# A change to a kernel

A Trainium2 kernel in raw Bass. Each change is traced through the code before it is run; then its result is given, and at the end why.

## The inputs

From the reference program:

~~~python
kernel_name = 'mk_conv_attn_hybrid_d2_conv_nchw384_r4_64b4a9'
~~~

The reference program's inputs, by name, type and shape:

~~~text
x: float32 [32, 96, 28, 28]
L0_conv_gate_w: float32 [96, 4]
L0_conv_gate_b: float32 [4]
L0_conv_w1: float32 [4, 96, 96]
L0_conv_b1: float32 [4, 96]
L0_conv_w2: float32 [4, 96, 96]
L0_conv_b2: float32 [4, 96]
L1_attn_qkv_w: float32 [96, 288]
L1_attn_qkv_b: float32 [288]
L1_attn_proj_w: float32 [96, 96]
L1_attn_proj_b: float32 [96]
L1_attn_lambda_k1: float32 [12, 8]
L1_attn_lambda_v1: float32 [12, 8]
L1_attn_lambda_k2: float32 [12, 8]
L1_attn_lambda_v2: float32 [12, 8]
L1_ffn_W1: float32 [384, 96]
L1_ffn_b1: float32 [384]
L1_ffn_W2: float32 [96, 384]
L1_ffn_b2: float32 [96]
~~~

## The kernel

This version passes the check below. Parts that the changes do not touch are left out, as marked.

~~~python
from contextlib import ExitStack
import numpy as np
import concourse.bass as bass
from concourse import mybir
ALU = mybir.AluOpType
ACT = mybir.ActivationFunctionType
AX = mybir.AxisListType
F32 = mybir.dt.float32
F16 = mybir.dt.float16
BF16 = mybir.dt.bfloat16
I32 = mybir.dt.int32
P = 128
BATCH, C, HW = 32, 96, 784
HALF = HW // 2
TOK = 112
CHUNKS = HW // TOK
CH_A = 4
E = 4
HID = E * C
TILES = HID // P
HEADS, HD = 12, 8
GN_GROUPS = 32
# ... lines 23 to 34 stand in the diff
W1_GS = HID // QGROUPS
W2_GS = C // QGROUPS
# ... lines 37 to 39 left out
GN_EPS = 1e-5
# ... lines 41 to 43 left out
F32_EXPONENT = 0x7F800000
W1_TINY = 1e-30
# ... lines 46 to 52 stand in the diff
    row = np.arange(C)
    same_head = row[:, None] // HD == row[None, :] // HD
# ... lines 55 to 62 left out
    for n in range(PARTS):
        for e in range(E):
            k[n * E + e, K_EXPERT + TILES * E + e] = 1.0
# ... lines 66 to 78 stand in the diff
            k[row, K_SEL + 2 + e] = 1.0
    return k
def wait_count(eng, sem, count):
    if isinstance(count, int) and count <= 0:
        return
    eng.wait_ge(sem, count)
def wait_apart(eng, sem, count, passed):
    eng.wait_ge(sem, count)
    eng.sem_inc(passed, 1)
def build(nc, x, gate_w, gate_b, w1, b1, w2, b2, qkv_w, qkv_b, proj_w, proj_b,
          lk1, lv1, lk2, lv2, W1, fb1, W2, fb2, consts, out):
    with ExitStack() as ctx:
        def sb(name, shape, dt=F32):
            return ctx.enter_context(nc.sbuf_tensor(name, shape, dt))
        def sem(name):
            return ctx.enter_context(nc.semaphore(name))
        ctx.enter_context(nc.allow_non_contiguous_dma(reason="small parameter columns"))
        ctx.enter_context(nc.allow_low_precision(reason="float32 carried as exact parts"))
        S = [ctx.enter_context(nc.psum_tensor(f"slot{k}", [P, 2, 512], F32)) for k in range(4)]
# ... lines 98 to 105 left out
        con = sb("con", [P, K_END])
# ... lines 107 to 120 left out
        differ = sb("differ", [1, 1], mybir.dt.int32)
        ones_b = sb("ones_b", [P, TOK], BF16)
        ones_f = sb("ones_f", [P, P])
        gw = sb("gw", [C, E])
# ... lines 125 to 146 left out
        pow_half = sb("pow_half", [P, CHUNKS])
        big = sb("big", [C + PARTS, BATCH, 2, HW], F16)
        x_all = big[0:C, :, :, :].rearrange("p b s n -> p (b s n)").bitcast(F32).rearrange(
            "p (b n) -> p b n", n=HW)
        y2_all = x_all
        stage = sb("stage", [P, 8 * HW])
        gn_scale = sb("gn_scale", [C, BATCH])
        gn_shift = sb("gn_shift", [C, BATCH])
        w0 = sb("w0", [TOK, BATCH * CHUNKS])
        ymax = sb("ymax", [P, QIMAGES * TILES])
        y2max = sb("y2max", [C, QIMAGES])
# ... lines 158 to 175 stand in the diff
        flags = sb("flags", [P, 2, E])
        flag_tmp = sb("flag_tmp", [P, 2, TILES + 1, E])
        row_flag = sb("row_flag", [P, 2, TILES + 1])
        differ_f = sb("differ_f", [1, 1])
# ... lines 180 to 223 left out
        gate_params = sem("gate_params")
        x_loaded = [sem(f"x_loaded{r}") for r in range(2)]
        ones_ready = sem("ones_ready")
        bigones_ready = sem("bigones_ready")
        setup_T = sem("setup_T")
        setup_dve = sem("setup_dve")
# ... lines 230 to 235 stand in the diff
        wmean_sum = sem("wmean_sum")
        wmean_ready = sem("wmean_ready")
        signs_ready = sem("signs_ready")
        parts_split = sem("parts_split")
# ... lines 240 to 246 stand in the diff
        gn_group = sem("gn_group")
        gn_sq_ready = sem("gn_sq_ready")
        gn_between = sem("gn_between")
        gn_var_ready = sem("gn_var_ready")
        gn_rstd = sem("gn_rstd")
        gn_coef = sem("gn_coef")
        gates_done = sem("gates_done")
        lbias_sum = sem("lbias_sum")
        lbias_ready = sem("lbias_ready")
        lrow_ready = sem("lrow_ready")
        diff_ready = sem("diff_ready")
        geq_ready = sem("geq_ready")
        rank_ready = sem("rank_ready")
        seen_ready = sem("seen_ready")
# ... lines 261 to 270 left out
        xn_lo_ready = sem("xn_lo_ready")
        w1_scaled = sem("w1_scaled")
        z_ready = sem("z_ready")
        h_ready = sem("h_ready")
# ... lines 275 to 334 left out
        x_bcn = x.rearrange("b c h w -> b c (h w)")
        out_bcn = out.rearrange("b c h w -> b c (h w)")
        FIRST, LAST = 4, BATCH
# ... lines 338 to 353 stand in the diff
                i = 2 * m + r
                if load:
                    wait_count(sp, yx_ready, i + 1)
                    sp.dma_start(xs[r][:, :], x_bcn[i + 2]).then_inc(xs_loaded[r], 16)
                if not isinstance(i, int) or i >= 2:
                    sp.wait_ge(t2T_evac, i - 1)
                    sp.dma_start(out_bcn[i - 2], t2T[r][:, :]).then_inc(t2T_stored[r], 16)
# ... lines 361 to 394 left out
            for j in range(QB):
                sp.wait_ge(tail_ready, j + 1)
                sp.dma_start(out_bcn[QIMAGES - QB + j], t2_tail[:, j, :]).then_inc(tail_stored[j % 2], 16)
            for r in range(2):
                sp.wait_ge(tail_stored[r], 16 * (QB // 2))
                sp.wait_ge(o_stored[r], 16 * FINISHED)
        @block.gpsimd
        def _(pool):
            nc.gpsimd.memset(ones_b[:, :], 1.0).then_inc(ones_ready, 1)
            nc.gpsimd.memset(ones_f[:, :], 1.0).then_inc(ones_ready, 1)
            nc.gpsimd.memset(minus_one[:, :], -1.0).then_inc(ones_ready, 1)
# ... lines 406 to 420 stand in the diff
                ins.then_inc(pool_step, 1)
                pool.wait_ge(pool_step, steps[0])
            def bf16_parts(dst, src, rows, width, masks):
# ... lines 424 to 428 left out
                then(nc.gpsimd.tensor_scalar(c, h, masks[:, 1:2], None, ALU.mult))
                then(nc.gpsimd.tensor_tensor(b, b, c, ALU.subtract))
# ... lines 431 to 437 stand in the diff
            gn_power(4)
            rows = slice(0, B_ROWS)
            bf16_parts(b2_parts[:, :], b2r[:, :], rows, C, con[rows, K_PART:K_PART + 2])
            for u in range(5, UNITS):
                gn_power(u)
            def rstd(n, b):
                pool.wait_ge(ln_mean[n], b + 1)
                nc.gpsimd.tensor_tensor(ln_ve[n][:, :], ln_mv[n][:, :, 1], ln_eps[:, :],
                                        ALU.add).then_inc(ln_var[n], 1)
                pool.wait_ge(ln_var[n], b + 1)
                nc.gpsimd.tensor_tensor(ln_rs[n][:, :], ln_ve[n][:, :], pow_half[0:TOK, 0:CHUNKS],
                                        ALU.pow).then_inc(ln_rstd[n], 1)
            def xn_rest(r, i):
                pool.wait_ge(xn_hi_ready, i + 1)
                nc.gpsimd.tensor_tensor(xn_lo[r][:, :], xn[r][:, :], xn_hi[r][:, :],
                                        ALU.subtract).then_inc(xn_lo_ready, 1)
            def step(m, r, next_=True):
                i = 2 * m + r
                if next_:
                    xn_rest(1 - r, i + 1)
                rstd(0, i)
                if not isinstance(i, int) or 0 < i <= QIMAGES:
                    rstd(1, i - 1)
# ... lines 461 to 469 left out
        def _(act):
# ... lines 471 to 491 left out
            act.wait_ge(*CONSTS_SET)
            act.dma_start(projb[0:1, :], proj_b.rearrange("(a n) -> a n", a=1)).then_inc(projb_loaded, 16)
            def squares(u):
# ... lines 495 to 541 stand in the diff
                    wait_count(act, z_ready, 3 * (i - 1))
                    wait_count(act, xn_lo_ready, i - 1)
                else:
                    wait_apart(act, z_ready, 3 * (i - 1), act_passed)
                    wait_apart(act, xn_lo_ready, i - 1, act_passed)
                nc.scalar.activation(xn[r][:, :], xs[r][:, :], ACT.Identity, scale=gn_scale[:, bass.ds(i, 1)],
                                     bias=gn_shift[:, bass.ds(i, 1)]).then_inc(xn_ready, 1)
                wait_apart(act, xn_ready, i + 1, act_passed)
                nc.scalar.copy(xn_hi[r][:, :], xn[r][:, :]).then_inc(xn_hi_ready, 1)
# ... lines 551 to 553 left out
            def step(m, r, experts=True, attend=True, out_=True, ffn=True, next_=True, between=False):
                i = 2 * m + r
                one, other = one_other(r)
                def relu(t):
                    act.wait_ge(z_ready, 3 * i + t + 1)
                    nc.scalar.activation(hT[:, t, :].rearrange("p (a n) -> p a n", a=2),
                                         halves((0, one, 2)[t], P),
                                         ACT.Relu, scale=w1_unit[:, t:t + 1],
                                         bias=b1c[:, t:t + 1]).then_inc(h_ready, 1)
                def exp_kv(q, k, j0, n):
                    act.wait_ge(kv_ready, 2 * (i - 1) + q + 1)
                    nc.scalar.activation(ekv[:, j0:j0 + n, :], chunks(k, n, 256, 2 * C), ACT.Exp,
                                         bias=minus_one[:, :]).then_inc(e_ready, 1)
                if experts:
                    relu(0)
                    relu(1)
                    relu(2)
                if attend:
                    act.wait_ge(x1T_ready, i)
                    nc.scalar.copy(*channels(xh1T[0:C, :], 0)).then_inc(xh1T_ready, 1)
                if out_:
                    act.wait_ge(t2p_ready, i - 1)
                    wait_count(act, t2T_stored[r], 16 * (m - 1))
                    nc.scalar.copy(*channels(t2T[r][:, :], one)).then_inc(t2T_evac, 1)
                if attend:
                    exp_kv(0, other, 0, CH_A)
                    exp_kv(1, 0, CH_A, CHUNKS - CH_A)
                if out_ and ffn:
                    wait_apart(act, x2p_ready, i - 1, act_passed)
                    nc.scalar.copy(*channels(big[0:C, i - 2, 0, :], other)).then_inc(hi_ready, 1)
                if experts and next_:
                    norm_image(m + r, 1 - r, i + 1)
                if between:
                    gate_exps(0)
                    act.wait_ge(signs_ready, 1)
                    nc.scalar.copy(W2last[:, :], W2b[:, TILES - 1, :])
                    gate_exps(1)
                if attend:
                    act.wait_ge(stp_ready, i)
                    nc.scalar.copy(St[:, :], S[one][0:C, 1, 0:C + 1]).then_inc(st_ready, 1)
# ... lines 594 to 600 stand in the diff
                for r in range(2):
                    step(m, r)
            step(LAST // 2 - 1, 0)
            step(LAST // 2 - 1, 1, next_=False)
            step(LAST // 2, 0, experts=False, ffn=False)
            def gelu_tile(g, b, t):
                wait_count(act, parts_ready, 3 * b + t - 2)
                wait_apart(act, y1_ready, 3 * b + t + 1, act_passed)
                nc.scalar.activation(gel[:, t, :].rearrange("p (a n) -> p a n", a=2), halves(t, P),
                                     ACT.Gelu, scale=s1[:, bass.ds(g, 1)]).then_inc(gelu_ready, 1)
            def gelu_hi(b, t, r):
                wait_apart(act, gelu_ready, 3 * b + t + 1, act_passed)
                if t == 0:
                    wait_count(act, y2_ready, b - 1)
                    if not isinstance(b, int):
                        act.sem_inc(act_passed, 1)
# ... lines 617 to 644 left out
        def _(pe):
            mm = nc.tensor.matmul
            def tr(o, i, start=True):
                rows = i.shape[0]
                return mm(o, i, ident[0:rows, 0:rows], start=start, stop=True, is_transpose=True,
                          skip_group_check=True)
            def group_stats(u):
                pe.wait_ge(gn_mv_ready, u + 1)
                mm(S[0][0:C, u % 2, 16:16 + UNIT], con[0:C, K_OWN:K_OWN + C], gn_mv[:, u % 2, :, 0],
                   start=True, stop=True, skip_group_check=True)
                mm(S[0][0:C, u % 2, 0:2 * UNIT], con[0:C, K_GROUP:K_GROUP + C],
                   gn_mv[:, u % 2, :, :].rearrange("p j k -> p (j k)"),
                   start=True, stop=False, skip_group_check=True).then_inc(gn_group, 1)
            def group_between(u):
# ... lines 659 to 719 stand in the diff
                tr(S[2][:, 1, t * C:(t + 1) * C],
                   w2_raw[:, :, :].rearrange("p e d -> p (e d)")[:, t * P:(t + 1) * P])
            tr(S[2][0:C, 1, HID:HID + C + 1], qkvw[:, 0:C])
            for t in range(TILES):
                tr(S[3][0:C, 0, t * P:(t + 1) * P], W1_raw[:, t, :])
            for t in range(TILES):
                tr(S[3][:, 1, t * C:(t + 1) * C], W2_raw[:, t * P:(t + 1) * P])
# ... lines 727 to 760 stand in the diff
                    for h in range(2):
                        ins = mm(S[k][:, h, 0:HALF], w[:, rows], x_part[:, h * HALF:(h + 1) * HALF],
                                 start=n == 0, stop=n == 2, skip_group_check=True)
                ins.then_inc(z_ready, 1)
            def to_channels(k, src, done):
                for j in range(CHUNKS):
                    ins = tr(flat(k)[0:C, j * P:j * P + TOK], src[:, j, :], start=j % CH_A == 0)
                ins.then_inc(done, 1)
# ... lines 769 to 790 left out
            def presences():
                pe.wait_ge(present_ready, 1)
                mm(S[3][:, 1, 0:2 * E], ones_f[0:ROWS, :], seen_e[:, :, :].rearrange("p k e -> p (k e)"),
                   start=True, stop=True, skip_group_check=True).then_inc(counts_ready, 1)
                pe.wait_ge(fold_in, 1)
                pe.wait_ge(parts_split, 2)
# ... lines 797 to 803 stand in the diff
            def y1_max_spread():
                pe.wait_ge(gdiag_ready, 1)
                mm(S[2][:, 1, 0:QGROUPS], ones_f[0:QGROUPS, :], gdiag[:, :], start=True, stop=True).then_inc(gbc, 1)
            def step(m, r, experts=True, attend=True, out_=True, ffn=True, scales=False):
                nonlocal mixed
                i = 2 * m + r
                one, other = one_other(r)
                def kv(q, k, j0, n):
                    for j in range(n):
# ... lines 813 to 819 stand in the diff
                    hidden(0, 0, r)
                    wait_count(pe, ymax_done, 3 * (i - 3) + 2)
                    if isinstance(i, int) and i == 1:
# ... lines 823 to 830 stand in the diff
                    pe.wait_ge(xh1_ready, i)
                    if not experts:
                        pe.wait_ge(ymax_done, 3 * QIMAGES)
                    to_channels(0, xh1, x1T_ready)
                if experts:
                    pe.wait_ge(h_ready, 3 * i + 2)
                if out_:
                    pe.wait_ge(t2_ready, i - 1)
                    to_channels(one, t2, t2p_ready)
# ... lines 840 to 846 stand in the diff
                    wait_count(pe, t2_ready, i - 1)
# ... lines 848 to 860 left out
                if experts:
                    mix(1, 2, r, True, CH_A + 1, CHUNKS - CH_A - 1).then_inc(yx_ready, 1)
                    if attend:
# ... lines 864 to 869 stand in the diff
                        pe.wait_ge(t1_ready, i + 1)
                if attend:
# ... lines 872 to 906 left out
            mixed = None
# ... lines 908 to 941 left out
            def group_scale_2(g):
                pe.wait_ge(g2one_ready, g + 1)
                mm(S[3][0:C, 1, 400:401], ones_f[0:1, 0:C], g2one[:, :], start=True, stop=True,
                   skip_group_check=True).then_inc(g2bc, 1)
# ... lines 946 to 967 left out
        def _(dve):
            V = nc.vector
            links = [0]
            def link(ins):
# ... lines 972 to 1033 stand in the diff
                ins.then_inc(w0_step, 1)
                dve.wait_ge(w0_step, w_links[0])
# ... lines 1036 to 1041 left out
            def first_weights(g):
# ... lines 1043 to 1050 left out
                wlink(V.tensor_tensor(gm[:, 2, :], gm[:, 2, :], gm[:, 3, :], ALU.max))
                wlink(V.tensor_tensor(gm[:, 2, :], gm[:, 2, :], gm[:, 4, :], ALU.subtract))
# ... lines 1053 to 1064 stand in the diff
            link(V.tensor_scalar(w1_unit[:, :].bitcast(I32), w1_max[:, :].bitcast(I32), F32_EXPONENT, None,
                                 ALU.bitwise_and))
            link(V.reciprocal(w1_inv[:, :], w1_unit[:, :]))
            V.tensor_tensor(w1_raw[:, :, :], w1_raw[:, :, :],
                            w1_inv[:, :].rearrange("p (t a) -> p t a", a=1).to_broadcast([P, TILES, C]),
                            ALU.mult).then_inc(w1_scaled, 1)
            V.tensor_tensor(lam_e[:, 2:4], lam[:, 0:4:2], lam[:, 1:4:2], ALU.mult).then_inc(lam_prod, 1)
# ... lines 1072 to 1077 left out
            V.tensor_copy(w2T[:, :, :], S[2][:, 1, 0:TILES * C].rearrange("p (t c) -> p t c", c=C)).then_inc(setup_copied, 1)
            V.tensor_reduce(wsum[0:C, 0, :], S[3][0:C, 0, 0:QGROUPS * W1_GS].rearrange("p (g n) -> p g n", n=W1_GS),
                            AX.X, ALU.add)
            V.tensor_reduce(wsum[:, 1, :], S[3][:, 1, 0:TILES * C].rearrange("p (t c) -> p t c", c=C)[
# ... lines 1082 to 1110 stand in the diff
            dve.wait_ge(counts_ready, 1)
            link(V.tensor_scalar(flags[:, :, :].rearrange("p k e -> p (k e)"), S[3][:, 1, 0:2 * E], 1.0, None, ALU.min))
            link(V.tensor_tensor(flags[:, 0, :], flags[:, 0, :], flags[:, 1, :], ALU.subtract))
            expert = con[:, K_EXPERT:K_EXPERT + (TILES + 1) * E].rearrange("p (t e) -> p t e", e=E)
            for v in range(2):
                fl = flags[:, v, :].rearrange("p (a e) -> p a e", a=1).to_broadcast([P, TILES + 1, E])
                ins = V.tensor_tensor(flag_tmp[:, v, :, :], expert, fl, ALU.mult)
# ... lines 1118 to 1124 stand in the diff
                                None, ALU.mult)
                return V.tensor_tensor(w2s[:, v, :, :], w2T[:, :, :],
# ... lines 1127 to 1132 left out
            dve.wait_ge(w0_ready, 1)
            first_weights_in(1)
            dve.wait_ge(conv_ready, 1)
            mixed = dve.value_load(differ[0:1, 0:1], min_val=0, max_val=1)
            def mask_a(i, k):
                dve.wait_ge(a_ready, i)
                V.tensor_tensor(Am[:, :], S[k][0:C, 0, 0:C], gauss[:, :], ALU.mult).then_inc(am_ready, 1)
# ... lines 1140 to 1172 left out
            def step(m, r, experts=True, attend=True, out_=True, ffn=True, scales=False):
                i = 2 * m + r
                a, f = i - 1, i - 2
                one, other = one_other(r)
# ... lines 1177 to 1337 left out
~~~

## The check

Each version is built for the chip and then run in the instruction-level simulator with its race detector on. The run must end, and the outputs must be finite and agree with the reference within bounds. A version can fail by a data race, a semaphore race, a deadlock, NaN or inf, wrong values, a read of memory that it has not written, or a refusal by the build. The simulator fills memory that was never written with NaN and refuses most reads of bytes that still belong to an earlier tile. The race detector takes semaphore waits and drains, with what follows from them, as order. Queue order serves between TensorE's matmuls and transposes, except in the row-tile case below; on another engine it does not order a compute instruction's write after an earlier compute instruction's read, whatever the distance. It also counts as data races, when nothing orders them, two engines on one PSUM bank and 32-partition quadrant, reads included; two matmuls from different row tiles of one tiling mode into one bank and quadrant; and two Pool instructions in which different Q7 cores both read or both write the same 16 partitions, the cores being counted from each operand's start partition. A wait on an engine's compute instruction covers its earlier compute instructions. Most reads of SBUF or PSUM bytes last written under another tensor's name are refused, padding included.

## Change 1, to the kernel above

~~~diff
--- before.py
+++ after.py
@@ -23,12 +23,16 @@
 GN_C = C // GN_GROUPS
 UNIT = 4
 UNITS = BATCH // UNIT
-GATE = 16
+GATE = 8
 GATES = BATCH // GATE
-ROWS = GATE * E
+G_COLS = GATE * E
+PIECES = [0, 2 * TOK, 4 * TOK, 5 * TOK]
+PIECE = 2 * TOK
+ROWS = len(PIECES) * G_COLS
 PAIRS = [(a, b) for a in range(E) for b in range(a + 1, E)]
-PAIR_ROWS = GATE * len(PAIRS)
-ZW = 2 * ROWS - E
+SIDE = ROWS // 2
+PAIR_ROWS = SIDE // E * len(PAIRS)
+ZW = 2 * G_COLS - E
 QGROUPS = 5
 QB = BATCH // QGROUPS
 QIMAGES = QGROUPS * QB
@@ -46,7 +50,7 @@
 PARTS = 3
 B_ROWS = PARTS * E
 (K_ID, K_GAUSS, K_HEAD, K_GROUP, K_OWN, K_EXPERT, K_PART, K_PART96, K_LAST, K_DIFF, K_RANK, K_SEL, K_END) = np.cumsum(
-    [0, P, C, C, C, C, (TILES + 1) * E, 2, 2, C + 1, PAIR_ROWS, ROWS, 2 + E]).tolist()
+    [0, P, C, C, C, C, (TILES + 1) * E, 2, 2, C + 1, PAIR_ROWS, SIDE, 2 + E]).tolist()
 def shape_constants():
     k = np.zeros((P, K_END), np.float32)
     k[:, K_ID:K_ID + P] = np.eye(P)
@@ -66,13 +70,15 @@
             k[n * E + e, K_PART:K_PART + 2] = n >= 1, n >= 2
         k[C + n, K_PART96:K_PART96 + 2] = n >= 1, n >= 2
     k[0, K_LAST + C] = 1.0
-    for j in range(GATE):
+    for j in range(SIDE // E):
         for n, (a, b) in enumerate(PAIRS):
             pair = j * len(PAIRS) + n
-            k[j * E + a, K_DIFF + pair] = 1.0
-            k[j * E + b, K_DIFF + pair] = -1.0
+            for side in (0, SIDE):
+                k[side + j * E + a, K_DIFF + pair] = 1.0
+                k[side + j * E + b, K_DIFF + pair] = -1.0
             k[pair, K_RANK + j * E + a] = -1.0
             k[pair, K_RANK + j * E + b] = 1.0
+    for j in range(ROWS // E):
         for e in range(E):
             row = j * E + e
             k[row, K_SEL:K_SEL + 2] = e - (E - 1), e - (E - 1) + 1
@@ -158,18 +164,20 @@
         gn_st = sb("gn_st", [C, 2, UNIT, 2, 6])
         gn_mv = sb("gn_mv", [C, 2, UNIT, 2])
         gn_sq = sb("gn_sq", [C, 2, UNIT])
-        gn_var = sb("gn_var", [C, 2, UNIT])
+        gn_nmean = sb("gn_nmean", [C, UNITS, UNIT])
+        gn_var = sb("gn_var", [C, UNITS, UNIT])
+        gn_eps = sb("gn_eps", [C, 1])
         zg = stage[0:C, 1960:1960 + 2 * UNIT * ZW].rearrange("p (a j w) -> p a j w", a=2, w=ZW)
-        sg = sb("sg", [C + 1, GATES, ROWS])
+        sg = sb("sg", [C + 1, GATES, G_COLS])
         lbias = sb("lbias", [ROWS, GATES])
-        lrow = [stage[0:ROWS, g * HW:(g + 1) * HW] for g in range(GATES)]
-        geq = stage[0:PAIR_ROWS, GATES * HW:GATES * HW + HALF].bitcast(BF16)
-        rank_w = sb("rank_w", [PAIR_ROWS, ROWS], BF16)
-        hit = stage[0:ROWS, 4928:4928 + 2 * HALF].bitcast(BF16).rearrange("p (k n) -> p k n", k=4)
-        seen = sb("seen", [ROWS, 2, GATES, 2])
+        lrow = [stage[0:ROWS, g * PIECE:(g + 1) * PIECE] for g in range(GATES)]
+        geq = stage[0:PAIR_ROWS, GATES * PIECE:(GATES + 1) * PIECE].bitcast(BF16).rearrange("p (q n) -> p q n", q=2)
+        rank_w = sb("rank_w", [PAIR_ROWS, SIDE], BF16)
+        hit = stage[0:ROWS, 4928:4928 + PIECE].bitcast(BF16).rearrange("p (k n) -> p k n", k=2)
+        seen = sb("seen", [ROWS, 2, GATES])
         seen_any = sb("seen_any", [ROWS, 2])
         seen_e = sb("seen_e", [ROWS, 2, E])
-        NG = CHUNKS * GATE
+        NG = CHUNKS * 2 * GATE
         ge = stage[0:TOK, 3360:3360 + NG * E].rearrange("p (n e) -> p n e", e=E)
         gm = stage[0:TOK, 3808:3808 + 6 * NG].rearrange("p (k n) -> p k n", k=6)
         gpair = stage[0:TOK, 4480:4480 + 4 * NG].rearrange("p (k n a) -> p k n a", k=2, a=2)
@@ -230,6 +238,7 @@
         w0_step = sem("w0_step")
         pool_step = sem("pool_step")
         fold_in = sem("fold_in")
+        flags_ready = sem("flags_ready")
         wsum_ready = sem("wsum_ready")
         lam_prod = sem("lam_prod")
         lam_exp = sem("lam_exp")
@@ -240,7 +249,11 @@
         projb_loaded = sem("projb_loaded")
         wq_ready = sem("wq_ready")
         bn_ready = sem("bn_ready")
+        x_tail = sem("x_tail")
         unit_gated = sem("unit_gated")
+        gn_nmean_ready = sem("gn_nmean_ready")
+        gn_shifted = sem("gn_shifted")
+        gn_shares = sem("gn_shares")
         setup_copied = sem("setup_copied")
         w0_ready = sem("w0_ready")
         gn_mv_ready = sem("gn_mv_ready")
@@ -338,16 +351,19 @@
         N_GATE_PARAMS = 3
         TWO_ONES = float(np.frombuffer(np.array([1.0, 1.0], np.float16).tobytes(), np.float32)[0])
         N_PARAMS = 17
-        CONSTS_SET = (ones_ready, 8)
+        CONSTS_SET = (ones_ready, 9)
         @block.sync
         def _(sp):
             for r in range(2):
                 sp.dma_start(x_all[:, 4 * r:4 * r + 4, :],
                              x_bcn[4 * r:4 * r + 4].rearrange("b c n -> c b n")).then_inc(x_loaded[r], 16)
-            for u in range(2, UNITS):
+            for u in range(2, UNITS - 1):
                 sp.wait_ge(x_loaded[u % 2], 16 * (u // 2))
                 sp.dma_start(x_all[:, u * UNIT:(u + 1) * UNIT, :],
                              x_bcn[u * UNIT:(u + 1) * UNIT].rearrange("b c n -> c b n")).then_inc(x_loaded[u % 2], 16)
+            for b, before, done in ((BATCH - 4, x_loaded[1], x_loaded[1]), (BATCH - 2, x_loaded[0], x_tail)):
+                sp.wait_ge(before, 16 * (UNITS // 2 - (before is x_loaded[1])))
+                sp.dma_start(x_all[:, b:b + 2, :], x_bcn[b:b + 2].rearrange("b c n -> c b n")).then_inc(done, 16)
             for r in range(2):
                 sp.dma_start(xs[r][:, :], x_bcn[r]).then_inc(xs_loaded[r], 16)
             def step(m, r, load=True):
@@ -406,15 +422,33 @@
             nc.gpsimd.memset(ln_eps[:, :], LN_EPS).then_inc(ones_ready, 1)
             nc.gpsimd.memset(pow_half[:, :], -0.5).then_inc(ones_ready, 1)
             nc.gpsimd.memset(projb[:, :], 0.0).then_inc(ones_ready, 1)
+            nc.gpsimd.memset(gn_eps[:, :], GN_EPS).then_inc(ones_ready, 1)
             pool.wait_ge(ones_ready, CONSTS_SET[1] - 2)
             nc.gpsimd.memset(xh1T[C:C + 1, :], 1.0).then_inc(ones_ready, 1)
             nc.gpsimd.memset(zg[:, :, :, :].rearrange("p a j w -> p (a j w)"), 0.0).then_inc(ones_ready, 1)
+            pool.wait_ge(gate_params, 16 * N_GATE_PARAMS)
             pool.wait_ge(*CONSTS_SET)
             nc.gpsimd.memset(big[C:C + PARTS, 0:QIMAGES, 0, :].bitcast(F32), TWO_ONES).then_inc(bigones_ready, 1)
             def gn_power(u):
+                b0 = u * UNIT
+                scale, shift = gn_scale[:, b0:b0 + UNIT], gn_shift[:, b0:b0 + UNIT]
+                gwv = gw[:, :].rearrange("p (a e) -> p a e", a=1).to_broadcast([C, UNIT, E])
+                def each(v):
+                    return v.rearrange("p (n a) -> p n a", a=1).to_broadcast([C, UNIT, E])
                 pool.wait_ge(gn_var_ready, u + 1)
-                nc.gpsimd.tensor_tensor(gn_scale[:, u * UNIT:(u + 1) * UNIT], gn_var[:, u % 2, :],
-                                        pow_half[0:C, 0:UNIT], ALU.pow).then_inc(gn_rstd, 1)
+                nc.gpsimd.tensor_tensor(scale, gn_var[:, u, :], pow_half[0:C, 0:UNIT],
+                                        ALU.pow).then_inc(gn_rstd, 1)
+                pool.wait_ge(gn_rstd, u + 1)
+                if u >= 2:
+                    pool.wait_ge(unit_gated, u - 1)
+                nc.gpsimd.tensor_tensor(zg[:, u % 2, :, G_COLS - E:G_COLS], gwv, each(scale),
+                                        ALU.mult).then_inc(gn_coef, 1)
+                pool.wait_ge(gn_nmean_ready, u + 1)
+                nc.gpsimd.tensor_tensor(shift, gn_nmean[:, u, :], scale, ALU.mult).then_inc(gn_shifted, 1)
+                pool.wait_ge(gn_shifted, u + 1)
+                g, j0 = b0 // GATE, b0 % GATE * E
+                nc.gpsimd.tensor_tensor(sg[0:C, g, j0:j0 + UNIT * E].rearrange("p (j e) -> p j e", e=E), gwv,
+                                        each(shift), ALU.mult).then_inc(gn_shares, 1)
             steps = [0]
             def then(ins):
                 steps[0] += 1
@@ -431,7 +465,6 @@
                 nc.gpsimd.tensor_copy(dst, b).then_inc(parts_split, 1)
             for u in range(4):
                 gn_power(u)
-            pool.wait_ge(gate_params, 16 * N_GATE_PARAMS)
             pool.wait_ge(params_loaded, 16 * N_PARAMS)
             rows = slice(C, C + PARTS)
             bf16_parts(W1b[rows, :], fb1r[rows, :], rows, HID, con[rows, K_PART96:K_PART96 + 2])
@@ -495,47 +528,47 @@
                 act.wait_ge(gn_group, u + 1)
                 nc.scalar.activation(gn_sq[:, u % 2, :], S[0][0:C, u % 2, 16:16 + UNIT],
                                      ACT.Square).then_inc(gn_sq_ready, 1)
-            def logit_rows(g, h):
-                act.wait_ge(gates_done, 2 * g + h + 1)
-                if h == 0:
-                    act.wait_ge(lbias_ready, g + 1)
-                nc.scalar.activation(lrow[g][:, h * HALF:(h + 1) * HALF], S[1][0:ROWS, h, 0:HALF], ACT.Identity,
+                act.wait_ge(gn_between, u + 1)
+                nc.scalar.activation(gn_var[:, u, :], S[0][0:C, u % 2, 1:2 * UNIT:2], ACT.Identity,
+                                     bias=gn_eps[:, :]).then_inc(gn_var_ready, 1)
+                nc.scalar.activation(gn_nmean[:, u, :], S[0][0:C, u % 2, 0:2 * UNIT:2], ACT.Copy,
+                                     scale=-1.0).then_inc(gn_nmean_ready, 1)
+            def logit_rows(g):
+                act.wait_ge(lbias_sum, g + 1)
+                nc.scalar.copy(lbias[:, g:g + 1], S[0][0:ROWS, 1, 24:25]).then_inc(lbias_ready, 1)
+                act.wait_ge(gates_done, g + 1)
+                act.wait_ge(lbias_ready, g + 1)
+                nc.scalar.activation(lrow[g][:, :], S[1][0:ROWS, g % 2, 0:PIECE], ACT.Identity,
                                      bias=lbias[:, g:g + 1]).then_inc(lrow_ready, 1)
-            def logit_bias(g):
-                act.wait_ge(lbias_sum, g + 1)
-                nc.scalar.copy(lbias[:, g:g + 1], S[0][0:ROWS, 0, 24:25]).then_inc(lbias_ready, 1)
             def gate_exps(g):
                 for n in range(2):
                     act.wait_ge(gate_exp_in, 2 * g + n + 1)
                     o = (ge[:, :, :], gm[:, 5, :])[n]
                     nc.scalar.activation(o, o, ACT.Exp).then_inc(gate_exp, 1)
-            for u in range(4):
-                squares(u)
+            squares(0)
+            squares(1)
+            logit_rows(0)
+            squares(2)
+            squares(3)
+            logit_rows(1)
+            squares(4)
             act.wait_ge(setup_T, 1)
             nc.scalar.activation(wqT[:, :], S[2][0:C, 1, HID:HID + C + 1], ACT.Copy,
                                  scale=float(HD) ** -0.5).then_inc(wq_ready, 1)
             nc.scalar.activation(lam_e[:, 0:2], S[2][0:C, 0, 400:402], ACT.Exp).then_inc(lam_exp, 1)
-            act.wait_ge(gn_group, 5)
-            logit_bias(0)
-            squares(4)
-            logit_rows(0, 0)
-            logit_rows(0, 1)
             squares(5)
+            logit_rows(2)
             act.wait_ge(wmean_ready, 1)
             for g in range(QGROUPS):
                 cols = slice(g * W1_GS, (g + 1) * W1_GS)
                 nc.scalar.activation(W1b[0:C, cols], S[3][0:C, 0, cols], ACT.Sign, bias=wmean[0:C, 0, g:g + 1])
+            squares(6)
             for g in range(QGROUPS):
                 cols = slice(g * W2_GS, (g + 1) * W2_GS)
                 ins = nc.scalar.activation(
                     W2b[:, :, cols], S[3][:, 1, 0:TILES * C].rearrange("p (t c) -> p t c", c=C)[:, :, cols],
                     ACT.Sign, bias=wmean[:, 1, g:g + 1])
             ins.then_inc(signs_ready, 1)
-            squares(6)
-            squares(7)
-            logit_bias(1)
-            logit_rows(1, 0)
-            logit_rows(1, 1)
             def norm_image(m, r, i):
                 act.wait_ge(xs_loaded[r], 16 * (m + 1))
                 if isinstance(i, int):
@@ -594,7 +627,10 @@
                     act.wait_ge(rp_ready, i)
                     nc.scalar.copy(R[:, :], S[one][0:C + 1, 0, 0:C]).then_inc(r_ready, 1)
             norm_image(0, 0, 0)
-            step(0, 0, attend=False, out_=False, between=True)
+            norm_image(0, 1, 1)
+            squares(7)
+            logit_rows(3)
+            step(0, 0, attend=False, out_=False, between=True, next_=False)
             for i in range(1, FIRST):
                 step(i // 2, i % 2, out_=i >= 2)
             with act.Fori(FIRST // 2, LAST // 2 - 1) as m:
@@ -659,61 +695,66 @@
                 pe.wait_ge(gn_sq_ready, u + 1)
                 mm(S[0][0:C, u % 2, 1:2 * UNIT:2], con[0:C, K_GROUP:K_GROUP + C], gn_sq[:, u % 2, :],
                    start=False, stop=True, skip_group_check=True).then_inc(gn_between, 1)
-            def gate_image(b, h):
-                j = b % GATE
-                o = ROWS - E - E * j
-                return mm(S[1][0:ROWS, h, 0:HALF], zg[:, b // UNIT % 2, b % UNIT, o:o + ROWS],
-                          x_all[:, b, h * HALF:(h + 1) * HALF], start=j == 0, stop=j == GATE - 1,
-                          skip_group_check=True)
-            def logit_shift(g):
-                mm(S[0][0:ROWS, 0, 24:25], sg[:, g, :], ones_f[0:C + 1, 0:1],
-                   start=True, stop=True, skip_group_check=True).then_inc(lbias_sum, 1)
-            def pair_differences(g, h):
-                pe.wait_ge(lrow_ready, 2 * g + h + 1)
-                mm(S[2][0:PAIR_ROWS, h, 0:HALF], con[0:ROWS, K_DIFF:K_DIFF + PAIR_ROWS],
-                   lrow[g][:, h * HALF:(h + 1) * HALF], start=True, stop=True,
-                   skip_group_check=True).then_inc(diff_ready, 1)
-            def ranks(g, h):
-                pe.wait_ge(geq_ready, 2 * g + h + 1)
-                mm(S[2][0:ROWS, h, 0:HALF], rank_w[:, :], geq[:, h * HALF:(h + 1) * HALF],
-                   start=True, stop=True, skip_group_check=True).then_inc(rank_ready, 1)
+            def gate_unit(u):
+                g = u // 2
+                pe.wait_ge(gn_coef, u + 1)
+                if u % 2 == 0 and g >= 2:
+                    pe.wait_ge(lrow_ready, g - 1)
+                for j in range(UNIT):
+                    k = u % 2 * UNIT + j
+                    o = G_COLS - E - E * k
+                    for p, first in enumerate(PIECES):
+                        ins = mm(S[1][p * G_COLS:(p + 1) * G_COLS, g % 2, 0:PIECE],
+                                 zg[:, u % 2, j, o:o + G_COLS], x_all[:, u * UNIT + j, first:first + PIECE],
+                                 start=k == 0, stop=k == GATE - 1, skip_group_check=True)
+                ins.then_inc(unit_gated, 1)
+                if u % 2 == 1:
+                    pe.wait_ge(gn_shares, u + 1)
+                    for p in range(len(PIECES)):
+                        ins = mm(S[0][p * G_COLS:(p + 1) * G_COLS, 1, 24:25], sg[:, g, :], ones_f[0:C + 1, 0:1],
+                                 start=True, stop=True, skip_group_check=True)
+                    ins.then_inc(lbias_sum, 1)
+                    pe.wait_ge(unit_gated, u + 1)
+                    pe.sem_inc(gates_done, 1)
+            def pair_differences(g):
+                pe.wait_ge(lrow_ready, g + 1)
+                wait_count(pe, seen_ready, g)
+                for q in range(2):
+                    rows = slice(q * SIDE, (q + 1) * SIDE)
+                    ins = mm(S[2][0:PAIR_ROWS, q, 0:PIECE], con[rows, K_DIFF:K_DIFF + PAIR_ROWS],
+                             lrow[g][rows, :], start=True, stop=True, skip_group_check=True)
+                ins.then_inc(diff_ready, 1)
+            def ranks(g):
+                pe.wait_ge(geq_ready, g + 1)
+                for q in range(2):
+                    ins = mm(S[2][q * SIDE:(q + 1) * SIDE, 0, PIECE:2 * PIECE], rank_w[:, :], geq[:, q, :],
+                             start=True, stop=True, skip_group_check=True)
+                ins.then_inc(rank_ready, 1)
             def logit_tokens(g):
-                for c in range(CHUNKS):
-                    ins = tr(S[3][0:TOK, g, g * 16 + c * ROWS:g * 16 + (c + 1) * ROWS],
-                             lrow[g][:, c * TOK:(c + 1) * TOK], start=c == 0)
+                pe.wait_ge(lrow_ready, 2 * g + 2)
+                for b in range(2):
+                    for c, o, rows in ((0, 0, 3 * G_COLS), (1, 3 * G_COLS, ROWS)):
+                        o += 16 * g + b * 7 * G_COLS
+                        ins = tr(S[3][0:TOK, g, o:o + rows], lrow[2 * g + b][0:rows, c * TOK:(c + 1) * TOK],
+                                 start=b == 0 and c == 0)
                 ins.then_inc(ltok_ready, 1)
-            def gate_unit(u, last_of_batch=False):
-                pe.wait_ge(gn_coef, u + 1)
-                if u == UNITS // GATES:
-                    pe.wait_ge(lrow_ready, 2)
-                if not last_of_batch:
-                    for j in range(UNIT):
-                        for h in range(2):
-                            ins = gate_image(u * UNIT + j, h)
-                        if j == 0:
-                            group_stats(u + 1)
-                        if j == 1:
-                            group_between(u + 1)
-                    ins.then_inc(unit_gated, 1)
-                    return
-                for h in range(2):
-                    ins = gate_image(u * UNIT, h)
-                if u + 1 < UNITS:
-                    group_stats(u + 1)
-                for h in range(2):
-                    for j in range(1, UNIT):
-                        ins = gate_image(u * UNIT + j, h)
-                    ins.then_inc(gates_done, 1)
-                    if h == 0 and u + 1 < UNITS:
-                        group_between(u + 1)
+            def unit(u, differ_of=None):
+                group_stats(u)
+                if differ_of is not None:
+                    pair_differences(differ_of)
+                group_between(u)
+                if differ_of is not None:
+                    ranks(differ_of)
+                gate_unit(u)
             pe.wait_ge(gate_params, 16 * N_GATE_PARAMS)
             pe.wait_ge(*CONSTS_SET)
-            group_stats(0)
-            group_between(0)
-            for u in range(3):
-                gate_unit(u)
+            unit(0)
+            unit(1)
+            unit(2, 0)
+            unit(3)
             pe.wait_ge(params_loaded, 16 * N_PARAMS)
             pe.wait_ge(w1_scaled, 1)
+            pe.wait_ge(seen_ready, 1)
             for t in range(TILES):
                 tr(S[2][0:C, 0, t * P:(t + 1) * P], w1_raw[:, t, :])
             for t in range(TILES):
@@ -727,34 +768,16 @@
             pe.wait_ge(lam_prod, 1)
             mm(S[2][0:C, 0, 400:402], con[0:C, K_HEAD:K_HEAD + C], lam_e[:, 2:4],
                start=True, stop=True, skip_group_check=True).then_inc(setup_T, 1)
-            pe.wait_ge(gn_coef, 4)
-            logit_shift(0)
-            gate_unit(3, last_of_batch=True)
+            unit(4)
             pe.wait_ge(wsum_ready, 1)
             mm(S[3][0:C, 0, 400:400 + QGROUPS], ones_f[0:C, 0:C], wsum[0:C, 0, :], start=True, stop=True,
                skip_group_check=True)
             mm(S[3][:, 1, 400:400 + QGROUPS], ones_f[:, :], wsum[:, 1, :], start=True, stop=True,
                skip_group_check=True).then_inc(wmean_sum, 1)
-            gate_unit(4)
             pe.wait_ge(setup_copied, 1)
-            for h in range(2):
-                pair_differences(0, h)
-            for h in range(2):
-                ranks(0, h)
-            gate_unit(5)
-            pe.wait_ge(signs_ready, 1)
-            logit_tokens(0)
-            gate_unit(6)
-            pe.wait_ge(gn_coef, 8)
-            pe.wait_ge(lbias_ready, 1)
-            logit_shift(1)
-            gate_unit(7, last_of_batch=True)
-            pe.wait_ge(seen_ready, 2)
-            for h in range(2):
-                pair_differences(1, h)
-            logit_tokens(1)
-            for h in range(2):
-                ranks(1, h)
+            unit(5, 1)
+            unit(6, 2)
+            unit(7)
             def hidden(t, k, r):
                 rows = slice(t * P, (t + 1) * P)
                 for n, (w, x_part) in enumerate(((w1_hi, xn_hi[r]), (w1_hi, xn_lo[r]), (w1_lo, xn_hi[r]))):
@@ -797,7 +820,6 @@
                 pe.wait_ge(projb_loaded, 16)
                 pe.wait_ge(conv_ready, 1)
                 pe.wait_ge(bigones_ready, 1)
-                return pe.value_load(differ[0:1, 0:1], min_val=0, max_val=1)
             def y1_max_row():
                 pe.wait_ge(gmax_ready, 1)
                 tr(S[2][0:QGROUPS, 0, 0:P], gmax1[:, :]).then_inc(gmaxT, 1)
@@ -813,7 +835,20 @@
                         ins = mm(chunks(k, n, 256, 2 * C)[:, j, :], xh1T[:, (j0 + j) * TOK:(j0 + j + 1) * TOK],
                                  qkvw[:, C:3 * C], start=True, stop=True, skip_group_check=True)
                     ins.then_inc(kv_ready, 1)
-                if experts:
+                if isinstance(i, int) and i == 0:
+                    pe.wait_ge(xn_lo_ready, 1)
+                    pe.wait_ge(lbias_ready, GATES)
+                    hidden(0, 0, r)
+                    pair_differences(GATES - 1)
+                    hidden(1, one, r)
+                    ranks(GATES - 1)
+                    pe.wait_ge(signs_ready, 1)
+                    for g in range(2):
+                        logit_tokens(g)
+                    pe.wait_ge(seen_ready, GATES)
+                    hidden(2, 2, r)
+                    pe.wait_ge(h_ready, 1)
+                elif experts:
                     pe.wait_ge(xn_lo_ready, i + 1)
                     wait_count(pe, t1_ready, i)
                     wait_count(pe, ymax_done, 3 * (i - 3) + 1)
@@ -823,8 +858,6 @@
                         pe.wait_ge(gate_exp_in, 3)
                     hidden(1, one, r)
                     wait_count(pe, ymax_done, 3 * (i - 3) + 3)
-                    if isinstance(i, int) and i == 0:
-                        pe.wait_ge(seen_ready, 4)
                     hidden(2, 2, r)
                     pe.wait_ge(h_ready, 3 * i + 1)
                 if attend:
@@ -840,7 +873,7 @@
                 if experts:
                     pe.wait_ge(h_ready, 3 * i + 3)
                     if mixed is None:
-                        mixed = presences()
+                        presences()
                     mix(1, 2, r, True, 0, 2)
                 if attend:
                     pe.wait_ge(xh1T_ready, i)
@@ -864,6 +897,7 @@
                         pe.wait_ge(f_ready, 2 * i)
                     if isinstance(i, int) and i == 0:
                         pe.wait_ge(parts_ready0, 1)
+                        mixed = pe.value_load(differ[0:1, 0:1], min_val=0, max_val=1)
                     with pe.If(mixed):
                         mix(0, 0, r, False, 0, CH_A)
                         mix(0, 0, r, False, CH_A, CHUNKS - CH_A).then_inc(d_ready, 1)
@@ -972,62 +1006,32 @@
                 links[0] += 1
                 ins.then_inc(setup_dve, 1)
                 dve.wait_ge(setup_dve, links[0])
-            def bn_images(u, images):
-                for j in images:
+            def bn_unit(u):
+                dve.wait_ge(x_loaded[u % 2], 16 * (u // 2 + 1))
+                for j in range(UNIT):
+                    if u == UNITS - 1 and j == UNIT - 2:
+                        dve.wait_ge(x_tail, 16)
                     for h in range(2):
                         ins = V.bn_stats(gn_st[:, u % 2, j, h, :],
                                          x_all[:, u * UNIT + j, h * HALF:(h + 1) * HALF])
-                return ins
-            def bn_unit(u):
-                dve.wait_ge(x_loaded[u % 2], 16 * (u // 2 + 1))
-                if u:
-                    bn_images(u, range(UNIT // 2))
-                    gn_variance(u - 1)
-                    ins = bn_images(u, range(UNIT // 2, UNIT))
-                else:
-                    ins = bn_images(u, range(UNIT))
                 ins.then_inc(bn_ready, 1)
-                if u:
-                    gn_coefs(u - 1)
+                wait_count(dve, gn_group, u - 1)
                 dve.wait_ge(bn_ready, u + 1)
                 for j in range(UNIT):
                     ins = V.bn_aggr(gn_mv[:, u % 2, j, :], gn_st[:, u % 2, j, :, :].rearrange("p h k -> p (h k)"))
                 ins.then_inc(gn_mv_ready, 1)
-            def gn_variance(u):
-                dve.wait_ge(gn_between, u + 1)
-                V.tensor_scalar(gn_var[:, u % 2, :], S[0][0:C, u % 2, 1:2 * UNIT:2], GN_EPS, None,
-                                ALU.add).then_inc(gn_var_ready, 1)
-            def gn_coefs(u):
-                g, bank = u * UNIT // GATE, S[0][0:C, u % 2, 0:2 * UNIT]
-                b0 = u * UNIT
-                if u >= 2:
-                    dve.wait_ge(unit_gated, u - 1 - (u - 2 >= 3))
-                    if u - 2 >= 3:
-                        dve.wait_ge(gates_done, 2)
-                dve.wait_ge(gn_rstd, u + 1)
-                scale = gn_scale[:, b0:b0 + UNIT]
-                link(V.scalar_tensor_tensor(gn_shift[:, b0:b0 + UNIT], bank[:, 0:2 * UNIT:2], -1.0, scale,
-                                            ALU.mult, ALU.mult))
-                gwv = gw[:, :].rearrange("p (a e) -> p a e", a=1).to_broadcast([C, UNIT, E])
-                def each(v):
-                    return v.rearrange("p (n a) -> p n a", a=1).to_broadcast([C, UNIT, E])
-                V.tensor_tensor(zg[:, u % 2, :, ROWS - E:ROWS], gwv, each(scale), ALU.mult)
-                j0 = b0 % GATE * E
-                V.tensor_tensor(sg[0:C, g, j0:j0 + UNIT * E].rearrange("p (j e) -> p j e", e=E), gwv,
-                                each(gn_shift[:, b0:b0 + UNIT]), ALU.mult).then_inc(gn_coef, 1)
             def pairs_compared(g):
-                for h in range(2):
-                    dve.wait_ge(diff_ready, 2 * g + h + 1)
-                    V.tensor_scalar(geq[:, h * HALF:(h + 1) * HALF], S[2][0:PAIR_ROWS, h, 0:HALF], 0.0, None,
-                                    ALU.is_ge).then_inc(geq_ready, 1)
+                dve.wait_ge(diff_ready, g + 1)
+                wait_count(dve, rank_ready, g)
+                V.tensor_scalar(geq[:, :, :], S[2][0:PAIR_ROWS, :, 0:PIECE], 0.0, None,
+                                ALU.is_ge).then_inc(geq_ready, 1)
             def ranks_seen(g):
-                wait_count(dve, seen_ready, 2 * g)
-                for h in range(2):
-                    dve.wait_ge(rank_ready, 2 * g + h + 1)
-                    for k in range(2):
-                        ins = V.tensor_scalar(hit[:, 2 * h + k, :], S[2][0:ROWS, h, 0:HALF], con[0:ROWS, K_SEL + k:K_SEL + k + 1],
-                                              None, ALU.is_equal, ALU.max, accum_out=seen[:, k, g, h:h + 1])
-                    ins.then_inc(seen_ready, 1)
+                wait_count(dve, seen_ready, g)
+                dve.wait_ge(rank_ready, g + 1)
+                for k in range(2):
+                    ins = V.tensor_scalar(hit[:, k, :], S[2][0:ROWS, 0, PIECE:2 * PIECE], con[0:ROWS, K_SEL + k:K_SEL + k + 1],
+                                          None, ALU.is_equal, ALU.max, accum_out=seen[:, k, g:g + 1])
+                ins.then_inc(seen_ready, 1)
             w_links = [0]
             def wlink(ins):
                 w_links[0] += 1
@@ -1053,12 +1057,20 @@
                 V.tensor_tensor(gm[:, 5, :], gm[:, 2, :], gm[:, 1, :], ALU.mult).then_inc(gate_exp_in, 1)
                 dve.wait_ge(gate_exp, 2 * g + 2)
                 wlink(V.tensor_scalar(gm[:, 0, :], gm[:, 5, :], 1.0, None, ALU.add))
-                V.reciprocal(w0[:, g * NG:(g + 1) * NG].rearrange("p (j c) -> p c j", c=CHUNKS),
-                             gm[:, 0, :].rearrange("p (c j) -> p c j", j=GATE)).then_inc(w0_ready, 1)
+                of_images = w0[:, g * NG:(g + 1) * NG].rearrange("p (b j c) -> p b c j", b=2, c=CHUNKS)
+                found = gm[:, 0, :].rearrange("p (b k j) -> p b k j", b=2, j=GATE)
+                V.reciprocal(of_images[:, :, 0:6:2, :], found[:, :, 0:3, :])
+                V.reciprocal(of_images[:, :, 1:7:2, :], found[:, :, 3:6, :])
+                V.reciprocal(of_images[:, :, 6, :], found[:, :, 6, :]).then_inc(w0_ready, 1)
             dve.wait_ge(*CONSTS_SET)
             dve.wait_ge(gate_params, 16 * N_GATE_PARAMS)
-            for u in range(4):
-                bn_unit(u)
+            bn_unit(0)
+            bn_unit(1)
+            V.tensor_copy(rank_w[:, :], con[0:PAIR_ROWS, K_RANK:K_RANK + SIDE])
+            bn_unit(2)
+            pairs_compared(0)
+            bn_unit(3)
+            ranks_seen(0)
             dve.wait_ge(params_loaded, 16 * N_PARAMS)
             link(V.tensor_reduce(w1_max[:, :], w1_raw[:, :, :], AX.X, ALU.max, apply_absolute_value=True))
             link(V.tensor_scalar(w1_max[:, :], w1_max[:, :], W1_TINY, None, ALU.max))
@@ -1082,29 +1094,28 @@
                 :, :, 0:QGROUPS * W2_GS].rearrange("p t (g n) -> p g t n", n=W2_GS),
                             AX.XY, ALU.add).then_inc(wsum_ready, 1)
             bn_unit(5)
+            pairs_compared(1)
             dve.wait_ge(wmean_sum, 1)
             V.tensor_scalar(wmean[0:C, 0, :], S[3][0:C, 0, 400:400 + QGROUPS], -1.0 / (W1_GS * C), None, ALU.mult)
             V.tensor_scalar(wmean[:, 1, :], S[3][:, 1, 400:400 + QGROUPS], -1.0 / (W2_GS * HID), None,
                             ALU.mult).then_inc(wmean_ready, 1)
-            V.tensor_copy(rank_w[:, :], con[0:PAIR_ROWS, K_RANK:K_RANK + ROWS])
+            ranks_seen(1)
             bn_unit(6)
-            pairs_compared(0)
+            pairs_compared(2)
             bn_unit(7)
+            ranks_seen(2)
             V.memset(W1b[0:C, QGROUPS * W1_GS:HID], 0.0)
             V.memset(W2b[:, :, QGROUPS * W2_GS:C], 0.0)
             V.tensor_scalar(qkvw[C:C + 1, C:3 * C], qkvw[C:C + 1, C:3 * C], 1.0, None, ALU.add)
             link(V.tensor_tensor(lam_e[:, 2:3], lam_e[:, 0:1], lam_e[:, 1:2], ALU.subtract))
-            gn_variance(7)
             link(V.tensor_scalar(lam_e[:, 3:4], lam_e[:, 2:3], LAMBDA_INIT, None, ALU.add))
             link(V.tensor_scalar(lam_e[:, 2:3], lam_e[:, 3:4], -1.0, 1.0, ALU.mult, ALU.add))
             V.tensor_scalar(gauss[:, :], con[0:C, K_GAUSS:K_GAUSS + C], lam_e[:, 2:3], None,
                             ALU.mult).then_inc(fold_in, 1)
-            gn_coefs(7)
-            ranks_seen(0)
-            pairs_compared(1)
-            ranks_seen(1)
-            dve.wait_ge(seen_ready, 4)
-            link(V.tensor_reduce(seen_any[:, :], seen[:, :, :, :].rearrange("p k g h -> p k (g h)"), AX.X, ALU.max))
+            pairs_compared(3)
+            ranks_seen(3)
+            dve.wait_ge(seen_ready, GATES)
+            link(V.tensor_reduce(seen_any[:, :], seen[:, :, :], AX.X, ALU.max))
             V.tensor_tensor(seen_e[:, :, :], seen_any[:, :].rearrange("p (k a) -> p k a", a=1).to_broadcast([ROWS, 2, E]),
                             con[0:ROWS, K_SEL + 2:K_SEL + 2 + E].rearrange("p (a e) -> p a e", a=1).to_broadcast(
                                 [ROWS, 2, E]), ALU.mult).then_inc(present_ready, 1)
@@ -1118,7 +1129,7 @@
             link(ins)
             V.tensor_reduce(differ_f[:, :], flags[0:1, 0, :], AX.X, ALU.max, apply_absolute_value=True)
             link(V.tensor_reduce(row_flag[:, :, :], flag_tmp[:, :, :, :], AX.X, ALU.add))
-            V.tensor_copy(differ[:, :], differ_f[:, :])
+            V.tensor_copy(differ[:, :], differ_f[:, :]).then_inc(flags_ready, 1)
             dve.wait_ge(parts_split, 2)
             def flagged(v):
                 V.tensor_scalar(bias2_parts[:, v, :], b2_parts[:, :], row_flag[0:B_ROWS, v, TILES:TILES + 1],
~~~

### Trace

1. Hunks in order.
- Constants: GATE 8, GATES 4, G_COLS 32, PIECE 224, ROWS 128, SIDE 64, PAIR_ROWS 96, ZW 60; K_DIFF written for both sides, K_RANK 64 wide.
- Buffers: gn_nmean, gn_var per unit, gn_eps; lrow, geq, hit re-cut in `stage`; NG stays 112.
- New semaphores: flags_ready, x_tail, gn_nmean_ready, gn_shifted, gn_shares. CONSTS_SET becomes 9.
- SP: unit 7 loaded in two halves.
- Pool: gn_power now writes scale, zg, shift, sg.
- ACT: squares reads S[0] twice more; logit_rows reads S[0] bank 1 column 24 and S[1] bank g%2; norm_image(0,1,1) moved up.
- PE: gate_unit by column tiles; pair_differences by row halves into S[2] banks 0 and 1; ranks into S[2] bank 0 columns 224:448; gate 3 and logit_tokens moved into step 0; `value_load` moved.
- DVE: bn_unit simplified, pairs and ranks interleaved, w0 in three reciprocals, flags_ready incremented.

2. Shapes. The four lrow take stage 0:896, geq 896:1120, zg 1960:2440, ge 3360:3808, hit 4928:5152: disjoint. logit_tokens offsets for g=1: 16, 112, 240, 336, ending at 464, inside one bank. Pieces 0, 224, 448, 560 give first chunks 0,2,4 (96 rows) and second chunks 1,3,5,6 (128 rows), as the three reciprocals map them. In ranks, a=0 at rank 0 sums to -3, equal to `e - (E - 1)`. The matmul outputs start at partitions 0, 32, 64, 96, which are column tile positions.

3. ones_ready. Three memsets, ln_eps, pow_half, projb, gn_eps make 7, matching `CONSTS_SET[1] - 2`; xh1T and zg make 9. The count holds.

4. x loads. x_loaded[0] counts units 0,2,4,6 to 64; x_loaded[1] units 1,3,5 to 48. Images 28,29 wait x_loaded[1] >= 48 and raise it to 64; images 30,31 wait x_loaded[0] >= 64 and raise x_tail. bn_unit(7) waits 64, then x_tail at j=2. One DMA is in flight per semaphore. PE reads x after gn_mv_ready of the unit.

5. Can PE write S[0] while ACT reads it? squares(u) reads bank u%2 after gn_group, then after gn_between. group_stats(u+2) rewrites that bank; PE passed gate_unit(u+1), which waits gn_coef >= u+2, so Pool passed `gn_nmean_ready >= u+1` in gn_power(u), the last ACT read of unit u. Closed.
For odd u the lbias matmuls write bank 1 after `pe.wait_ge(gn_shares, u + 1)`, which follows gn_nmean_ready u+1. ACT copies column 24 before squares(u+1); group_stats(u+2) follows gn_coef u+2, hence gn_var_ready u+2, issued after that copy. For g=2 the copy follows squares(5) and precedes squares(6): the same chain. For g=3, `pe.wait_ge(lbias_ready, GATES)` precedes hidden(0,0), and that ACT instruction follows squares(7).

6. SBUF reuse in the statistics. gn_mv slot u%2: `wait_count(dve, gn_group, u - 1)` covers group_stats(u-2). gn_st is rewritten by bn_stats(u) after bn_aggr(u-2) read it on DVE; bn_unit(u-1) waited bn_ready u, an instruction issued after bn_aggr(u-2), which covers it. gn_sq slot: squares(u-2) itself waited gn_between u-1. zg slot: `pool.wait_ge(unit_gated, u - 1)`. Pool chains scale, zg, shift, sg through gn_rstd and gn_shifted, all operands starting at partition 0. gn_eps reaches ACT after `act.wait_ge(*CONSTS_SET)`.

7. S[1]. Gate g fills bank g%2; for g>=2 `pe.wait_ge(lrow_ready, g - 1)` covers the ACT read of gate g-2. start=True at k=0 clears only the quadrant of its piece, per the Trainium skill, PSUM — Partial Sum Buffer. hidden(1, one) follows pair_differences(3), which waits lrow_ready 4. gates_done is raised only after the wait on unit_gated u+1, so it signals completion.

8. S[2], row tiles. pair_differences q=0 (rows 0:64) writes bank 0, q=1 (rows 64:128) bank 1: different banks. Does q=1 of gate g meet another row tile in bank 1? Earlier writes there lie behind seen_ready g or setup_copied. ranks(g) waits geq_ready g+1, after the DVE read of both banks. pair_differences(g+1) waits seen_ready g+1. The setup transposes wait seen_ready 1; `setup_copied` precedes unit(5,1). ACT reads S[2] (wqT, lam_e) after squares(4) and before squares(5). pair_differences(1) comes after group_stats(5) and `setup_copied` but before group_between(5). Does anything order it after those ACT reads? gate_unit(4) covers only gn_nmean_ready 5, from squares(4), which precedes them. So PE has no wait on an ACT instruction after wqT, unless setup_copied or wsum_ready follows a DVE wait on wq_ready and lam_exp. DVE reads S[2] bank 1 for w2T while ACT reads the same bank for wqT, so the passing code needs a DVE wait on wq_ready, or on a later ACT compute instruction, before it; lines 1072 to 1077 are left out. Such a wait covers wqT; the lam_e read of bank 0 comes after it on ACT, and lam_exp must be waited before the DVE w1T reads of bank 0. In the old code pair_differences(0) also followed gate_unit(4), whose gn_coef 5 came from squares(4), issued after both reads; that cover is gone. What remains lies in unseen lines.

9. Deadlock trace. DVE pairs_compared(0) after bn_unit(2) needs PE unit(2), which needs lrow_ready 1 from ACT after squares(1): available. pair_differences(1) in unit(5) needs seen 1 and lrow 2: done. group_between(5) needs squares(5). DVE pairs_compared(1), wmean, ranks_seen(1) follow. ACT waits wmean_ready before squares(6); DVE reaches it after diff_ready 2, which needs no ACT progress beyond logit_rows(1). ACT norm_image(0,1,1) waits with counts 0 and 0, needs gn_scale of image 1, ordered through gn_group 7. Pool xn_rest(0,0) comes after gn_power(7), which needs squares(7), issued after both norm_image calls without waiting on Pool. No cycle appears.

10. The moved `value_load` of differ on PE. DVE writes differ and increments flags_ready, but no printed line waits on flags_ready; the diff adds none. PE loads after `pe.wait_ge(parts_ready0, 1)`. That semaphore's increment is not printed; if it comes from flagged, issued on DVE after the copy, it covers the write. The old load in presences stood after conv_ready, which DVE itself waits on at `dve.wait_ge(conv_ready, 1)` before its own load, so that order came through flagged as well. mix(1,2,True) before it needs flagged weights, and presences keeps the conv_ready wait. The load only moved later, so its cover remains.

11. logit_tokens. PE waits signs_ready before writing S[3]; ltok_ready counts 2 as before. presences writes S[3] bank 1 after the wait on gate_exp_in 3 only at i=1; at i=0 columns 0:8 are written before DVE first_weights_in(1) reads bank 1: counts_ready precedes that read on DVE, `dve.wait_ge(counts_ready, 1)`. rank_w is written before pairs_compared(0), covered by geq_ready 1.

12. Weighing. Counts, shapes and waits close on printed lines. The riskiest access is pair_differences(1) writing S[2] against the ACT wqT and lam_e reads; one guard is `pe.wait_ge(setup_copied, 1)`, which relies on DVE waits that the shared banks already demand. No fault follows from printed lines; the forecast is a pass, with a race there as the next most likely outcome.

Verdict before the run: it passes the check (chance of passing: 62 in 100).

### Result

The version passed the check.

## Why change 1 passed

A near version failed with a data race:

~~~text
PsumBankConflict: PSUM bank conflict (core 0): PE WRITE(slot2) and the earlier PE WRITE(slot2) both use PSUM bank 4, partitions 0-31, and nothing orders them: the earlier instruction is PE instruction #45 and engine PE is only synchronized with PE instructions through #42. PSUM collision: two Tensor Engine matmuls from different row tiles (stationary operands at SBUF partitions 0 and 64, tiling mode 64x128) write the same PSUM bank quadrant (partitions 0-95 and 0-95) without ordering. The PE array runs different row tiles of one tiling mode concurrently; on trn2 this is NRT error 1004 (PSUM_COLLISION) at 4 or more fp32 columns per matmul and silently wrong sums at 1-2 columns.
[cut]
~~~

From that version to this one:

~~~diff
--- before.py
+++ after.py
@@ -719,15 +719,14 @@
             def pair_differences(g):
                 pe.wait_ge(lrow_ready, g + 1)
-                wait_count(pe, geq_ready, g)
+                wait_count(pe, seen_ready, g)
                 for q in range(2):
                     rows = slice(q * SIDE, (q + 1) * SIDE)
-                    ins = mm(S[2][0:PAIR_ROWS, 0, q * PIECE:(q + 1) * PIECE], con[rows, K_DIFF:K_DIFF + PAIR_ROWS],
+                    ins = mm(S[2][0:PAIR_ROWS, q, 0:PIECE], con[rows, K_DIFF:K_DIFF + PAIR_ROWS],
                              lrow[g][rows, :], start=True, stop=True, skip_group_check=True)
                 ins.then_inc(diff_ready, 1)
             def ranks(g):
                 pe.wait_ge(geq_ready, g + 1)
-                wait_count(pe, seen_ready, g)
                 for q in range(2):
-                    ins = mm(S[2][q * SIDE:(q + 1) * SIDE, 1, 0:PIECE], rank_w[:, :], geq[:, q, :],
+                    ins = mm(S[2][q * SIDE:(q + 1) * SIDE, 0, PIECE:2 * PIECE], rank_w[:, :], geq[:, q, :],
                              start=True, stop=True, skip_group_check=True)
                 ins.then_inc(rank_ready, 1)
@@ -1025,5 +1024,5 @@
                 dve.wait_ge(diff_ready, g + 1)
                 wait_count(dve, rank_ready, g)
-                V.tensor_scalar(geq[:, :, :].rearrange("p q n -> p (q n)"), S[2][0:PAIR_ROWS, 0, 0:2 * PIECE], 0.0, None,
+                V.tensor_scalar(geq[:, :, :], S[2][0:PAIR_ROWS, :, 0:PIECE], 0.0, None,
                                 ALU.is_ge).then_inc(geq_ready, 1)
             def ranks_seen(g):
@@ -1031,5 +1030,5 @@
                 dve.wait_ge(rank_ready, g + 1)
                 for k in range(2):
-                    ins = V.tensor_scalar(hit[:, k, :], S[2][0:ROWS, 1, 0:PIECE], con[0:ROWS, K_SEL + k:K_SEL + k + 1],
+                    ins = V.tensor_scalar(hit[:, k, :], S[2][0:ROWS, 0, PIECE:2 * PIECE], con[0:ROWS, K_SEL + k:K_SEL + k + 1],
                                           None, ALU.is_equal, ALU.max, accum_out=seen[:, k, g:g + 1])
                 ins.then_inc(seen_ready, 1)
~~~

The weakest place is `pair_differences`. Its two matmuls take `con[rows, K_DIFF:K_DIFF + PAIR_ROWS]` from partitions 0 and 64, so they are different row tiles, both write output partitions 0-95, and no wait stands between them. The Trainium skill, PSUM — Partial Sum Buffer, states that different row tiles may not use one bank at the same time; the message agrees. The output `S[2][0:PAIR_ROWS, q, 0:PIECE]` gives each row tile its own bank.

The near version wrote `S[2][0:PAIR_ROWS, 0, q * PIECE:(q + 1) * PIECE]`: disjoint columns of one bank, bank 4 in the message. Counting from 1, `unit(0)` issues 19 matmuls, `unit(1)` 23, and `group_stats(2)` two more. So #45 is likely q=0 of `pair_differences(0)`, and #42 the last `lbias_sum` matmul, known through `lrow_ready`.

With both banks taken, `ranks` moves to bank 0 at `PIECE:2 * PIECE`. Two waits keep that sharing ordered. `pe.wait_ge(geq_ready, g + 1)` puts `ranks(g)` after both difference matmuls and their DVE read. `wait_count(pe, seen_ready, g)` holds `pair_differences(g)` until `ranks_seen(g - 1)` has read bank 0. A version without either wait is not run, nor is the chip.

The trace in hindsight. Step 8 decided it, finding the row tiles in "different banks".

Step 9 is false in "needs no ACT progress beyond logit_rows(1)": `diff_ready` 2 follows `gate_unit(4)`, which waits `gn_coef` 5 and so needs `squares(4)`. That still precedes the `wmean_ready` wait, so no cycle forms.

Step 8 is false in one detail: `gate_unit(4)` waits `gn_coef` 5, which Pool raises before it waits `gn_nmean_ready` 5, so the cover is `gn_var_ready` 5 and `gn_nmean_ready` 4. Both still precede the ACT reads, so the conclusion drawn there is unchanged.

Step 11 is false in tying `presences` to "only at i=1": it runs once, at i=0, where `mixed` is then set.

Left-out lines carried step 8 (ACT reads for `wqT` and `lam_e`), step 10 (`parts_ready0` covering `differ`), step 7 (`one`) and step 9 (`xn_rest(0,0)`). The pass settles, for the simulator, that the accesses in steps 8 and 10 are ordered, not by which line.

To carry over. When a change splits a matmul by stationary rows into back-to-back matmuls of one tiling mode starting at different partitions (here 0 and 64) that write the same output partitions, check that each writes its own PSUM bank or has a wait or an explicit drain between them; disjoint columns do not suffice. If that split pushes another result into a shared bank, recheck the waits against every reader of that bank.
